# A change to a kernel

A Trainium2 kernel in Tile. Each change is traced through the code before it is run; then its result is given, and at the end why.

## The inputs

From the reference program:

~~~python
kernel_name = 'mk_conv_preact_d4_conv_nchw64_d0df46'
~~~

The reference program's inputs, by name, type and shape:

~~~text
x: float32 [4, 64, 256, 256]
L0_conv_w_in: float32 [384, 64]
L0_conv_w_dw: float32 [384, 1, 3, 3]
L0_conv_fft_filter: float32 [384, 1, 1, 8, 5]
L0_conv_w_out: float32 [64, 192]
L1_conv_kernel: float32 [64, 64, 3, 3]
L2_conv_core: float32 [64, 64, 1, 1]
L2_conv_periphery: float32 [8]
L2_conv_threshold: float32 [1]
L2_conv_scale: float32 [1]
L3_conv_weights1: float32 [64, 64, 16, 16, 2]
L3_conv_weights2: float32 [64, 64, 16, 16, 2]
~~~

## The kernel

This version passes the check below. Parts that the changes do not touch are left out, as marked.

~~~python
from contextlib import ExitStack
from itertools import count
import numpy as np
import concourse.bass as bass
import concourse.tile as tile
from concourse import mybir
from concourse._compat import with_exitstack
F32 = mybir.dt.float32
U32 = mybir.dt.uint32
AF = mybir.ActivationFunctionType
ALU = mybir.AluOpType
PSUM = bass.MemoryType.PSUM
DRAM = bass.MemoryType.DRAM
C = 64
HID = 192
PATCH = 8
# ... lines 17 to 41 left out
def _fno_dft(H, W):
    m = MODES
    kh = np.concatenate([np.arange(m), np.arange(-m, 0)])
    kw = np.arange(m)
    ah = 2 * np.pi * np.outer(np.arange(H), kh) / H
    eh = np.stack([np.cos(ah), -np.sin(ah)], -1).reshape(128, H // 128, 4 * m)
    aw = 2 * np.pi * np.outer(np.arange(W), kw) / W
    cw, sw = np.cos(aw), np.sin(aw)
    ew = np.stack([np.concatenate([cw, -sw], 1), np.concatenate([sw, cw], 1)], 1)
    ew = ew.reshape(W // 128, 128, 2, 2 * m)
    ei = np.stack([np.cos(ah), -np.sin(ah)], 0).transpose(2, 0, 1)
    ei = ei.reshape(2, m, 2, H).transpose(2, 1, 0, 3).reshape(2 * m, 2, H)
    ck = np.where(kw == 0, 1.0, 2.0)[:, None] / (H * W)
    iw = np.concatenate([ck * cw.T, -ck * sw.T], 0)
    return eh, ew, ei, np.concatenate([iw] * 4, 0)
def _constants(H, W):
    eh, ew, ei, iw = _fno_dft(H, W)
# ... lines 59 to 63 left out
    half = np.arange(128) // C
    ones = half[:, None] == half[None, :]
    g32 = (np.arange(128) % 32) // (C // GROUPS)
    avg32 = (g32[:, None] == g32[None, :]) / np.sum(g32 == 0)
    chan = np.arange(128) % C
    sel32 = np.stack([np.arange(128)[:, None] + 32 * k == chan[None, :] for k in range(2)], 1)
    sel32[32:] = False
    out = {
        "c_ident": np.eye(128), "c_avg32": avg32, "c_sel32": sel32, "c_kext": _patch_kernel(), "c_avg": avg, "c_avgp": avgp, "c_avgx": avgx,
        "c_ones": ones, "c_eh": eh, "c_ew": ew, "c_ei": ei, "c_iw": iw,
    }
    return {k: np.ascontiguousarray(v, dtype=np.float32) for k, v in out.items()}
def _layouts(i):
# ... lines 77 to 83 stand in the diff
        "x": a["x"],
        "w_in": a["L0_conv_w_in"][by_block].T,
        "w_dw": a["L0_conv_w_dw"].reshape(2 * HID, 9)[order].reshape(3, 128, 9).transpose(1, 0, 2),
        "filt": a["L0_conv_fft_filter"].reshape(2 * HID, 40)[order].T,
        "w_out": a["L0_conv_w_out"].T[by_class],
        "k3": a["L1_conv_kernel"].transpose(1, 2, 3, 0),
        "core": a["L2_conv_core"].reshape(C, C).T,
        "peri": np.broadcast_to(a["L2_conv_periphery"], (128, 8)),
# ... lines 92 to 98 left out
class _Net:
    def __init__(self, ctx, tc, a):
        self.tc, self.nc, self.a = tc, tc.nc, a
        self.B, _, self.H, self.W = a["x"].shape
        nc = self.nc
        cp = self.cp = ctx.enter_context(tc.tile_pool(name="const", bufs=1))
        self.sp = ctx.enter_context(tc.tile_pool(name="stat", bufs=2))
        dp = ctx.enter_context(tc.tile_pool(name="scratch", bufs=1, space=DRAM))
        self.xs = [
# ... lines 108 to 116 stand in the diff
        self.r = [cp.tile([128, self.B], F32, name=f"r{n}") for n in range(4)]
        self.nb = [cp.tile([128, self.B], F32, name=f"nb{n}") for n in range(4)]
    def load(self, name, pool=None):
        src = self.a[name]
        t = (pool or self.cp).tile(list(src.shape), F32, name=f"sb_{name}")
        self.nc.sync.dma_start(t, src)
        return t
    def after(self, dma, ins):
        why = mybir.DependencyInfo(mybir.DependencyClass.Sync, mybir.DependencyReason.DATA)
        self.tc.add_manual_dep(dma.ins, ins.ins.name, why, reason="pace")
    def slot(self, k, name):
        return self.slots.tile([128, 11, self.W + 2], F32, tag=f"y{k}", name=name)
    def next_norms(self):
        for parts in list(self.norms):
# ... lines 131 to 137 stand in the diff
    def sums_parts(self, n, b, acc, c, size):
        nc, sp = self.nc, self.sp
        def aggregate(mv):
            t = sp.tile([128, 2], F32, tag="sums", name=f"sums{n}_{b}")
            nc.vector.tensor_reduce(t, acc.rearrange("p k s -> p s k"), mybir.AxisListType.X, ALU.add)
            nc.vector.tensor_scalar(t, t, 1.0 / size, None, ALU.mult)
            nc.vector.tensor_copy(mv[:, 0:1], t[:, 0:1])
            d = sp.tile([128, 1], F32, tag="sumd", name=f"sumd{n}_{b}")
# ... lines 146 to 149 left out
    def group_norm_parts(self, n, b, bst, avg=None):
        same, moved = avg or (self.avg, self.avg)
        nc, sp = self.nc, self.sp
        mv = sp.tile([128, 2], F32, tag="mv", name=f"mv{n}_{b}")
        if callable(bst):
            bst(mv)
        else:
            nc.vector.bn_aggr(mv, bst.rearrange("p n s -> p (n s)"))
        yield
        ps = self.small(f"gn{n}_{b}")
        nc.tensor.matmul(ps[:, 0:1], same, mv[:, 0:1], start=True, stop=True)
        if moved is not same:
            nc.tensor.matmul(ps[:, 1:2], moved, mv[:, 0:1], start=True, stop=True)
        gm = sp.tile([128, 1], F32, tag="gm", name=f"gm{n}_{b}")
        nc.vector.tensor_copy(gm, ps[:, 0:1])
        d = sp.tile([128, 1], F32, tag="gd", name=f"gd{n}_{b}")
        nc.vector.tensor_sub(d, mv[:, 0:1], gm)
        q = sp.tile([128, 1], F32, tag="gq", name=f"gq{n}_{b}")
        nc.vector.scalar_tensor_tensor(q, d, d, mv[:, 1:2], ALU.mult, ALU.add)
        if moved is not same:
# ... lines 170 to 173 left out
        v = sp.tile([128, 1], F32, tag="gv", name=f"gvs{n}_{b}")
# ... lines 175 to 178 left out
    def group_norm32_parts(self, n, b, bst):
        nc, sp, avg, sel = self.nc, self.sp, self.avg32, self.sel32
        mv = sp.tile([128, 2, 2], F32, tag="mv2", name=f"mv{n}_{b}")
        for k in range(2):
            nc.vector.bn_aggr(mv[:, k, :], bst[:, k].rearrange("p n s -> p (n s)"))
        yield
        ps = self.small(f"gn{n}_{b}")
        nc.tensor.matmul(ps[:, 0:2], avg, mv[:, :, 0], start=True, stop=True)
        rn = sp.tile([128, 2, 2], F32, tag="rn2", name=f"rn{n}_{b}")
        gm = sp.tile([128, 2], F32, tag="gm2", name=f"gm{n}_{b}")
        nc.vector.tensor_copy(gm, ps[:, 0:2])
        d = sp.tile([128, 2], F32, tag="gd2", name=f"gd{n}_{b}")
# ... lines 191 to 196 left out
        v = sp.tile([128, 2], F32, tag="gv2", name=f"gvs{n}_{b}")
# ... lines 198 to 207 left out
    def normalize(self, dst, src, n, b, p0=0, p1=128):
# ... lines 209 to 211 left out
    def layer0(self, dst):
        with ExitStack() as ctx:
            self._layer0(ctx, dst)
    def _layer0(self, ctx, dst):
        tc, nc, a, B, H, W = self.tc, self.nc, self.a, self.B, self.H, self.W
        pool = lambda name, bufs, **k: ctx.enter_context(tc.tile_pool(name=name, bufs=bufs, **k))
        pp = pool("l0p", 1, space=PSUM)
        turn = count()
        def quad(name):
            return pp.tile([128, 4, 512], F32, tag=f"p{next(turn) % 2}", name=name)
        self.small = lambda name: quad(name)[:, 0, :]
        P = PATCH
        HW2 = W // 2
        NP = H // P
        HC = W // P // 2 + 1
        CW = 2 * HC
        NJ = H // 8
        Q = 32
        NC = 112
        PB = HID // 4
        NR = 11
        L = CW * NR
        NG = PB // 4
        halves = [slice(0, C), slice(C, 128)]
        quarters = [slice(k * Q, (k + 1) * Q) for k in range(4)]
        blocks = [(b, i0) for b in range(B) for i0 in range(-1, NP, NR)]
# ... lines 238 to 244 stand in the diff
        src_t = a["x"].rearrange("b c (j s r) w -> b c j s r w", r=4, s=2)
        def input_stats(t, k, bst):
            tf = t.rearrange("p r w -> p (r w)")
            n = 4 * W // 512
            for i in range(n):
                nc.vector.bn_stats(bst[:, k * n + i, :], tf[:, i * 512 : (i + 1) * 512])
        new_bst0 = lambda b: self.sp.tile([128, NJ * 4 * W // 512, 6], F32, tag="bst0", name=f"bst0_{b}")
        ctx_a = ExitStack()
        p_a = ctx_a.enter_context(tc.tile_pool(name="l0a", bufs=1))
        p_s = ctx_a.enter_context(tc.tile_pool(name="l0as", bufs=7))
        filt, kext = self.load("filt", p_a), self.load("c_kext", p_a)
        wdw = self.load("w_dw", p_a)
        tab = p_a.tile([128, 6, 5, 225], F32, name="tab")
        kx = p_a.tile([128, 17, 17], F32, name="kx")
        def tables(t):
# ... lines 260 to 262 left out
            at = lambda y, x: kx[:, y : y + 15, x : x + 15]
            for y in range(3):
                w = lambda x: wdw[:, t, 3 * y + x : 3 * y + x + 1]
                o = lambda c: tab[:, y, c].rearrange("p (u v) -> p u v", v=15)
                nc.vector.tensor_scalar(o(0), at(y, 0), w(0), None, ALU.mult)
                nc.vector.tensor_scalar(o(1), at(y, 2), w(2), None, ALU.mult)
                nc.vector.scalar_tensor_tensor(o(2), at(y, 1), w(1), o(0), ALU.mult, ALU.add)
                nc.vector.scalar_tensor_tensor(o(3), at(y, 1), w(1), o(1), ALU.mult, ALU.add)
                nc.vector.scalar_tensor_tensor(o(4), at(y, 2), w(2), o(2), ALU.mult, ALU.add)
# ... lines 272 to 275 left out
        ROWS = {"own": {6: 3, 7: 0}, "next": {6: 2, 7: 4}}
        COLS = {"own": {6: 2, 7: 0}, "next": {6: 1, 7: 3}}
        def pieces():
# ... lines 279 to 281 left out
            for base, rk, ck in ((32, "own", "own"), (96, "own", "next"), (112, "next", "own"), (140, "next", "next")):
# ... lines 283 to 293 left out
        def weights(t, copies):
            for hh in range(2):
# ... lines 296 to 305 left out
                    if n == 1:
                        d = d.rearrange("p a b c -> p a (b c)")
                    copies[k % len(copies)](d, s)
                for h in range(2):
                    for k, cols in ((0, [(0, 0, C), (C, 96, NC - C)]), (1, [(0, Q, NC)])):
                        for n0, c0, n in cols:
                            nc.gpsimd.dma_start(
# ... lines 313 to 321 stand in the diff
            (blocks[p][0], blocks[p][1] + t) for t in range(NR + 1) if 0 <= blocks[p][1] + t < NP
        ]
        def load_x(row, p_x=p_x):
            b, i = row
            x0[row] = p_x.tile([128, P, HW2], F32, tag="x", name=f"x0_{b}_{i}")
            for s in range(2):
                nc.sync.dma_start(x0[row][halves[s]], a["x"][b, :, P * i : P * i + P, s * HW2 : (s + 1) * HW2])
        def normalize_x(row):
            b, i = row
            xn = xns[row] = p_xn.tile([128, HW2 // P, P, P], F32, tag="xn", name=f"xn_{b}_{i}")
            self.normalize(
                xn.rearrange("p m r w -> p r m w"), x0.pop(row).rearrange("p r (m w) -> p r m w", w=P), 0, b
            )
        E1, O1, O2, E2 = 0, HC, 1, HC
        def expand(p, kb, t):
            b, i0 = blocks[p]
            ps = quad(f"psu_{p}_{kb}_{t}")
            xn = xns[b, i0 + t]
# ... lines 340 to 361 stand in the diff
                return
            w = wl[j] = p_w.tile([128, 2, 4, NC], F32, tag="w", name=f"w_{j}")
            nc.sync.dma_start(
                w, wts[k // 8][:, :, :, 4 * (k % 8) : 4 * (k % 8) + 4].rearrange("h i k c n -> (h i) k c n")
            )
        UNITS = ((64, 16, 0, 1), (80, 28, 1, 0), (108, 4, 1, 1))
        def cells(h, c, down, right):
            v = u[halves[h], c]
            o, step = (((E1, O1 - E1), (O1, E1 + 1 - O1)), ((E2, O2 - E2), (O2, E2 + 1 - O2)))[h][right]
            return bass.AP(
                tensor=v.tensor, offset=v.offset + down * CW + o, ap=[v.ap[0], [CW, NR], [step, 2], [1, HC]]
            )
        def convolve(p, kb, g):
            ps = quad(f"pc_{p}_{kb}_{g}")
            G = NG * kb + g
            w = wl[p * (HID // 8) + G // 2]
            out = lambda lo, m, k, h: ps[lo : lo + m, 2 * k + h, 0:L].rearrange("p (i x j) -> p i x j", i=NR, x=2)
            for k in range(2):
                for c in range(2):
                    for h in range(2):
                        nc.tensor.matmul(
                            out(C * c, C, k, h), w[halves[h], k, 2 * (G % 2) + c, 0:C], cells(h, 4 * g + 2 * k + c, 0, 0),
                            start=True, stop=False, tile_position=(h * C, c * C), skip_group_check=True,
                        )
            for n, (c0, m, down, right) in enumerate(UNITS):
                for k in range(2):
                    for c in range(2):
                        q = C * c + Q * (1 - k)
                        for h in range(2):
                            nc.tensor.matmul(
                                out(q, m, k, h), w[halves[h], k, 2 * (G % 2) + c, c0 : c0 + m],
                                cells(h, 4 * g + 2 * k + c, down, right),
                                start=False, stop=(n == 2), tile_position=(h * C, q), skip_group_check=True,
                            )
            h = p_h.tile([128, 2, L], F32, tag="h", name=f"h_{p}_{kb}_{g}")
# ... lines 397 to 399 left out
            if p not in gs:
                gs[p] = p_g.tile([2, HID // 2, 2 * Q, L], F32, tag="g", name=f"g_{p}")
            nc.gpsimd.dma_start(gs[p][:, 2 * G : 2 * G + 2].rearrange("k c p l -> (c p) k l"), h)
# ... lines 403 to 408 left out
        def rows_in(p, r):
            b, i0 = blocks[p]
            lo, hi = (max(0, -i0), NR) if r < P - 1 else (0, min(NR, NP - 1 - i0))
            return lo, hi, i0 + lo + (r == P - 1), (r + 1) % P
        def load_g(p, r, half):
            pools, queues = sources[p == NB - 1], (nc.sync, (nc.sync, nc.scalar)[p == NB - 1])
            g1 = pools[0].tile([128, 4, L], F32, tag="g1", name=f"g1_{p}_{r}_{half}")
            g6 = pools[1].tile([128, 2, L], F32, tag="g6", name=f"g6_{p}_{r}_{half}")
            loads[p, r, half] = g1, g6
            q0 = 4 * half
            for x, p0, q, n in planes(r):
                part = lambda lo, m: (max(q, lo), min(q + n, lo + m))
                for k in range(2):
                    at = (x ^ k) * Q + p0 - q
                    lo, hi = part(q0, 4)
                    if lo < hi:
                        queues[k].dma_start(g1[halves[k], lo - q0 : hi - q0], gs[p][k, 0:C, at + lo : at + hi])
                    for s in range(2):
                        lo, hi = part(q0 + 2 * s, 2)
                        if lo < hi:
                            queues[k].dma_start(
                                g6[quarters[2 * s + k], lo - q0 - 2 * s : hi - q0 - 2 * s],
                                gs[p][k, C : HID // 2, at + lo : at + hi],
                            )
        def load_r(p, r):
            lo, hi, j0, rr = rows_in(p, r)
            rt = rts[p, r] = sources[p == NB - 1][2].tile([128, NR, HW2], F32, tag="r", name=f"r_{p}_{r}")[:, 0 : hi - lo]
            for s in range(2):
# ... lines 437 to 454 stand in the diff
                o, d = at(2 * bank), at(2 * bank + 1) - at(2 * bank)
                return bass.AP(
                    tensor=g.tensor, offset=g.offset + lo * CW + o, ap=[g.ap[0], [L + d, 2], [CW, m], [1, 8]]
                )
# ... lines 459 to 485 stand in the diff
                bst1[b] = (self.stats_tile(f"bst1_{b}", 72), count())
            bst, slot = bst1[b]
            for k in range(0, m, 4):
                v = rt[:, k : min(k + 4, m)].rearrange("p i w -> p (i w)")
                nc.vector.bn_stats(bst[:, next(slot), :], v)
            if p % NI == NI - 1 and r == P - 1:
                self.norms.append(self.group_norm_parts(1, b, bst))
            for s in range(2):
                nc.gpsimd.dma_start(xr(dst[b])[rr][:, j0 : j0 + m, s * HW2 : (s + 1) * HW2], rt[halves[s]])
        def load_stats(b, j):
            t = st[b, j] = p_x.tile([128, 4, W], F32, tag="x", name=f"st{b}_{j}")
            for s in range(2):
                nc.sync.dma_start(t[halves[s]], src_t[b, :, j, s])
        def next_stats(b, j):
            if b not in bst0s:
                bst0s[b] = new_bst0(b)
            input_stats(st.pop((b, j)), j, bst0s[b])
            if j == NJ - 1:
                self.norms.append(self.group_norm_parts(0, b, bst0s.pop(b)))
# ... lines 505 to 509 left out
        with ordered:
            bst0 = new_bst0(0)
            flat = a["x"][0].rearrange("c (s h) w -> (c s) (h w)", s=2)
            avgs = [self.load(name, p_a) for name in ("c_avgp", "c_avgx")]
# ... lines 514 to 519 left out
            for s in range(2):
                nc.sync.dma_start(win[halves[s]], a["w_in"].rearrange("c (k n) -> c k n", k=4))
                nc.sync.dma_start(wo6[halves[s]], a["w_out"][128:HID])
            nc.sync.dma_start(wo1, a["w_out"][0:128])
            for k in range(7):
                first_stats(k)
            copies = [nc.scalar.copy, nc.gpsimd.tensor_copy, nc.scalar.copy]
            for k in range(NJ):
                if k % 10 == 0 and k < 30:
                    tables(k // 10)
                    weights(k // 10, copies)
                input_stats(parts.pop(k), k, bst0)
                first_stats(k + 7)
            rows = rows_of(0)
            for row in rows[:7]:
# ... lines 535 to 541 stand in the diff
                normalize_x(row)
            ctx_a.close()
            p_1, p_6 = (pool(n, 2, side="right") for n in ("l0g1", "l0g6"))
            p_r = pool("l0r", 2, side="right")
            ctx_u = ExitStack()
            u = ctx_u.enter_context(tc.tile_pool(name="l0u", bufs=1))
            u = u.tile([128, PB, (NR + 1) * CW + 2], F32, name="u")
            sources = [[p_1, p_6, p_r]]
            rows_u = u[:, :, 0 : (NR + 1) * CW].rearrange("p c (t w) -> p c t w", w=CW)
            lo, hi = halves
            nc.gpsimd.memset(rows_u[lo, :, :, E1], 0.0)
            nc.gpsimd.memset(rows_u[lo, :, :, O1 + HC - 1], 0.0)
            nc.gpsimd.memset(rows_u[hi, :, :, 0], 0.0)
# ... lines 555 to 577 stand in the diff
                    break
                b, i0 = blocks[p]
                rows = rows_of(p)
                after = rows_of(p + 1) if p + 1 < NB else []
                fresh = [row for row in after if row not in xns]
                for t in (0, NR):
                    if not 0 <= i0 + t < NP:
                        nc.gpsimd.memset(rows_u[:, :, t], 0.0)
                nk = [] if b + 1 >= B else list(range(p % NI * NJ // NI, (p % NI + 1) * NJ // NI))
                loaded = []
                for kb in range(4):
# ... lines 589 to 602 stand in the diff
                                if len(loaded) == 2 or not nk:
                                    for k in loaded[: 1 if nk else 2]:
                                        next_stats(b + 1, loaded.pop(0))
                                if nk:
                                    k = nk.pop(0)
                                    load_stats(b + 1, k)
                                    loaded.append(k)
                            if kb == 2 and g == NG - 1:
# ... lines 611 to 617 left out
                for row in rows:
                    if row not in after:
                        xns.pop(row)
    def layer1(self, src, dst):
        with ExitStack() as ctx:
            self._layer1(ctx, src, dst)
    def _layer1(self, ctx, src, dst):
        tc, nc, a, B, H, W = self.tc, self.nc, self.a, self.B, self.H, self.W
        pool = lambda name, bufs, **k: ctx.enter_context(tc.tile_pool(name=name, bufs=bufs, **k))
        cp, p_t = pool("l1c", 1), pool("l1t", 2)
        p_s, p_o, pp = pool("l1s", 2), pool("l1o", 3), pool("l1p", 1, space=PSUM)
        p_i = pool("l1i", 2)
        turn = count()
        def pair(name):
            return pp.tile([128, 2, 512], F32, tag=f"p{next(turn) % 4}", name=name)
# ... lines 633 to 635 left out
        halves = [slice(0, C), slice(C, 128)]
        xns = [self.slot(2, f"xn1_{k}")[:, 0:10] for k in range(2)]
        for t in xns:
            nc.gpsimd.memset(t[:, :, 0 : W + 2 : W1], 0.0)
        its = [(b, r0) for b in range(B) for r0 in range(0, H, 16)]
        NI = len(its)
        xt, ts, ms, sums, outs, acc, folded = ({} for _ in range(7))
        def load(n):
            if n >= NI:
                return
            b, r0 = its[n]
            x = xt[n] = self.slot(n % 2, f"x1_{n}")[:, 0:10, 0:W]
            for s in range(2):
                top = r0 + 8 * s - 1
                i0, i1 = max(0, -top), min(10, H - top)
                nc.sync.dma_start(x[halves[s], i0:i1], src[b][:, top + i0 : top + i1, :])
        for n in range(3):
            load(n)
        wk = cp.tile([128, 3, 3, C], F32, name="wk")
        for s in range(2):
            nc.sync.dma_start(wk[halves[s]], a["k3"])
        gs = [wk[:, 0]] + [cp.tile([128, 3, C], F32, name=f"wg{k}") for k in range(2)] + [wk[:, 2]]
        side = cp.tile([128, 3, C], F32, name="wside")
        nc.vector.tensor_add(side, wk[:, 0], wk[:, 2])
        for g, op in ((gs[1], nc.vector.tensor_add), (gs[2], nc.vector.tensor_sub)):
            op(g, side, wk[:, 1])
            nc.vector.tensor_scalar(g, g, 0.5, None, ALU.mult)
        half = cp.tile([128, C], F32, name="half")
        for s in range(2):
            nc.vector.tensor_scalar(half[halves[s]], self.ident[halves[s], halves[s]], 0.5, None, ALU.mult)
        junk = cp.tile([128, 2, 4, W], F32, name="junk")
        def fold(b):
# ... lines 668 to 672 left out
            nc.vector.scalar_tensor_tensor(w[:, 0], half, t[:, 0:1], gs[1][:, 1], ALU.mult, ALU.add)
            nc.vector.tensor_scalar(w[:, 1], half, t[:, 0:1], None, ALU.mult)
            nc.vector.tensor_sub(w[:, 1], gs[2][:, 1], w[:, 1])
            folded[b] = t[:, 1:2], w
        def normalize(n):
# ... lines 678 to 680 left out
            x, xn = xt.pop(n), xns[n % 2]
            i0, i1 = 0, 10
            if r0 == 0:
                i0 = 1
                fold(b)
                nc.gpsimd.memset(xn[0:C, 0, 1:W1], 0.0)
                self.normalize(xn[C:128, 0, 1:W1], x[C:128, 0], 1, b, C, 128)
            if r0 + 16 == H:
                i1 = 9
                nc.gpsimd.memset(xn[C:128, 9, 1:W1], 0.0)
                self.normalize(xn[0:C, 9, 1:W1], x[0:C, 9], 1, b, 0, C)
            self.normalize(xn[:, i0:i1, 1:W1], x[:, i0:i1], 1, b)
        def transform(n, *which):
            if n >= NI:
                return
            xn = xns[n % 2]
            if n not in ts:
                ts[n] = p_t.tile([128, 4, 4, W + 2], F32, tag="t", name=f"t_{n}")
            d = [xn[:, k : k + 7 : 2] for k in range(4)]
# ... lines 700 to 707 left out
        def product(n, i):
            m = ms[n, i] = pair(f"m{i}_{n}")
            w = [gs[i][:, dx] for dx in range(3)]
            if i in (1, 2):
                w[1] = folded[its[n][0]][1][:, i - 1]
            for dx in range(3):
                for s in range(2):
                    for j in range(2):
                        nc.tensor.matmul(
                            rows2(m)[halves[j], s], w[dx][halves[s]],
                            ts[n][halves[s], i, 2 * j : 2 * j + 2, dx : dx + W],
                            start=(dx == 0), stop=(dx == 2),
                        )
        def fetch(n):
            t = sums[n, 1] = p_s.tile([128, 2, 512], F32, tag="s1", name=f"s1_{n}")
            nc.scalar.activation(t, ms.pop((n, 1)), AF.Identity, bias=folded[its[n][0]][0])
        def middle(n):
            m1, m2 = sums.pop((n, 1)), ms.pop((n, 2))
# ... lines 726 to 728 left out
        def result(n, i):
# ... lines 730 to 732 left out
            nc.vector.tensor_add(
                outs[n][:, :, r : r + 3 : 2], rows2(ms.pop((n, i))), rows2(sums.pop((n, i)))
            )
        def finish(n):
# ... lines 737 to 739 left out
            o = outs.pop(n)
            k = r0 // 16
            if k == 0:
                acc[b] = self.sp.tile([128, H // 16, 2], F32, tag="acc", name=f"acc_{b}")
            nc.scalar.activation(junk, o, AF.Identity, accum_out=acc[b][:, k, 0:1])
            if k == 0:
                acc["c", b] = self.sp.tile([128, 1], F32, tag="accc", name=f"accc_{b}")
# ... lines 747 to 749 left out
            for j in range(2):
                nc.gpsimd.dma_start(v[j], o[halves[j]])
            if r0 + 16 == H:
                self.norms.append(self.sums_parts(2, b, acc.pop(b), acc.pop(("c", b)), H * W // 2))
# ... lines 754 to 757 left out
        ):
# ... lines 759 to 761 left out
            for n in range(NI):
                load(n + 3)
# ... lines 764 to 775 left out
                self.next_norms()
                ts.pop(n)
            finish(NI - 1)
    def layer2(self, src, dst):
        with ExitStack() as ctx:
            self._layer2(ctx, src, dst)
    def _layer2(self, ctx, src, dst):
        tc, nc, a, B, H, W = self.tc, self.nc, self.a, self.B, self.H, self.W
        pool = lambda name, bufs, **k: ctx.enter_context(tc.tile_pool(name=name, bufs=bufs, **k))
        cp, p_q = pool("l2c", 1), pool("l2q", 5)
        p_z, p_m, p_s, p_r = pool("l2z", 1), pool("l2m", 2), pool("l2s", 4), pool("l2r", 3)
        p_d, pp = pool("l2d", 1), pool("l2p", 1, space=PSUM)
        turn = count()
        def pair(name):
            return pp.tile([128, 2, 512], F32, tag=f"p{next(turn) % 4}", name=name)
        self.small = lambda name: pair(name)[:, 0, :]
        rows2 = lambda t: t.rearrange("p z (r w) -> p z r w", r=2)
        Q = 32
        W1 = W + 1
        halves = [slice(0, C), slice(C, 128)]
        quarters = [slice(k * Q, (k + 1) * Q) for k in range(4)]
        z = p_z.tile([128, 2, 10, W + 2], F32, name="z")
        its = [(b, r0) for b in range(B) for r0 in range(0, H, 32)]
        NI = len(its)
        xt, xn, rt, q, masks, sels, po, bst = ({} for _ in range(8))
        def load(n, g, s, ins=None):
            if n >= NI:
                return
            b, r0 = its[n]
            if s == 0:
                xt[n, g] = self.slot(((2 * n + g) % 3) % 2, f"x2_{n}_{g}")[:, 0:10, 0:W]
            top = r0 + 16 * g + 8 * s - 1
            i0, i1 = max(0, -top), min(10, H - top)
            d = nc.sync.dma_start(xt[n, g][halves[s], i0:i1], src[b][:, top + i0 : top + i1, :])
            if ins:
                self.after(d, ins)
        for n, g in ((0, 0), (0, 1), (1, 0)):
            for s in range(2):
                load(n, g, s)
        xns = [self.slot(k, f"xn2_{i}")[:, 0:10] for i, k in enumerate((2, 2, 1))]
        for t in xns + [z[:, 0], z[:, 1]]:
            nc.gpsimd.memset(t[:, :, 0 : W + 2 : W1], 0.0)
        ones = cp.tile([128, Q], F32, name="ones")
        nc.vector.memset(ones, 1.0)
        peri, thr, scl = self.load("peri", cp), self.load("thr", cp), self.load("scl", cp)
        nthr = cp.tile([128, 1], F32, name="nthr")
        nc.vector.tensor_scalar(nthr, thr, -1.0, None, ALU.mult)
        wc = cp.tile([128, C], F32, name="wc")
        for s in range(2):
            nc.sync.dma_start(wc[halves[s]], a["core"])
        eye = cp.tile([128, Q], F32, name="eye2")
        nc.vector.tensor_copy(eye, self.ident[:, 0:Q])
        for k in range(1, 4):
            nc.vector.tensor_add(eye, eye, self.ident[:, k * Q : (k + 1) * Q])
        wp = cp.tile([128, 8, Q], F32, name="wp")
# ... lines 831 to 833 left out
        def outer(t, n, h, j):
            b, r0 = its[n]
            v = t[b].rearrange("(q p) (g x) w -> p g q (x w)", q=2, g=H // 16)
            g0, x0 = r0 // 16, (8 * h + 2 * j) * W
            return v[:, g0 : g0 + 2, :, x0 : x0 + 2 * W]
        def load_r(n, h, g, ins=None):
            if n >= NI:
                return
            if g == 0:
                rt[n, h] = p_r.tile([128, 2, 2, 2 * W], F32, tag="r", name=f"r2_{n}_{h}")
            for j in range(4):
                d = nc.sync.dma_start(rt[n, h][quarters[j], g], outer(src, n, h, j)[:, g])
                if ins:
                    self.after(d, ins)
        def normalize(n, g):
# ... lines 849 to 851 left out
            x = xt.pop((n, g))
            t = xn[n, g] = xns[(2 * n + g) % 3]
# ... lines 854 to 878 left out
        def divergence(n, g, loads={}):
# ... lines 880 to 917 left out
        def tap(ps, w, n, h, dy, dx, **flags):
            for g in range(2):
                for k in range(2):
                    i = 2 * g + k
                    for j in range(4):
                        ins = nc.tensor.matmul(
                            rows2(ps[g])[quarters[j], k], w[quarters[i]],
                            z[quarters[i], h, 2 * j + dy : 2 * j + dy + 2, dx : dx + W],
                            tile_position=(i * Q, j * Q), **flags,
# ... lines 927 to 934 left out
        def periphery(n, h, loads={}):
# ... lines 936 to 966 left out
        ):
# ... lines 968 to 975 left out
            for s in range(2):
                load(1, 1, s)
            for g in range(2):
                load_r(0, 0, g)
                normalize(1, g)
            for n in range(NI):
                centre(n, 0)
                periphery(n, 0, {1: [(load, (n + 2, 0, 0))], 4: [(load, (n + 2, 0, 1))]})
# ... lines 984 to 986 left out
                self.next_norms()
                divergence(n + 1, 0, {0: [(load, (n + 2, 1, 0))], 4: [(load, (n + 2, 1, 1))]})
# ... lines 989 to 991 left out
                self.next_norms()
                centre(n, 1)
                periphery(n, 1, {0: [(load_r, (n, 1, 0))], 3: [(load_r, (n, 1, 1))]})
# ... lines 995 to 999 left out
                self.next_norms()
                convolve(n + 1)
                differ(n + 1, 1, 3)
                divergence(n + 1, 1, {1: [(load_r, (n + 1, 0, 0))], 5: [(load_r, (n + 1, 0, 1))]})
# ... lines 1004 to 1010 left out
                for h in range(2):
                    rt.pop((n, h))
                for g in range(2):
                    masks.pop((n, g), None)
                    xn.pop((n, g), None)
    def layer3(self, src, dst):
        with ExitStack() as ctx:
            self._layer3(ctx, src, dst)
    def _layer3(self, ctx, src, dst):
        tc, nc, a, B, H, W = self.tc, self.nc, self.a, self.B, self.H, self.W
        pool = lambda c, name, bufs, **k: c.enter_context(tc.tile_pool(name=name, bufs=bufs, **k))
        M = MODES
        NH, NW = H // 128, W // 128
        CC, NK = 4, 2
        NX, NY = 8, 5
        turn = count()
        def load(b, c0, name, x=None):
            if x is None:
                k = next(turn) % NX
                if k < 6:
                    x = self.slot(k % 3, name).rearrange("p r w -> p (r w)")[:, 0 : CC * NH * W]
                    x = x.rearrange("p (c n w) -> p c n w", c=CC, n=NH)
                else:
                    x = p_k.tile([128, CC, NH, W], F32, tag="k", name=name)
            nc.sync.dma_start(
                x.rearrange("p c n w -> p c (n w)"),
                src[b][c0 : c0 + CC].rearrange("c (p n) w -> p c (n w)", n=NH),
            )
            return x
        p_k, p_b = pool(ctx, "l3k", NX - 6), pool(ctx, "l3b", 2)
# ... lines 1041 to 1043 left out
        def load_again(i, pool=None):
# ... lines 1045 to 1052 left out
            again[i] = load(b, c0, name, x)
        first = {c0: load(0, c0, f"x3_0_{c0}") for c0 in range(0, NX * CC, CC)}
        cp = pool(ctx, "l3c", 1)
        eh = self.load("c_eh", cp)
        ew = cp.tile([128, NW, 2, 2 * M], F32, name="ew")
        nc.sync.dma_start(ew, a["c_ew"].rearrange("n p r f -> p n r f"))
        ei, iw = self.load("c_ei", cp), self.load("c_iw", cp)
        xm = cp.tile([128, 2, M, M, 2, B], F32, name="xm")
        om = cp.tile([128, M, B, 3, M], F32, name="om")
        halves = [slice(0, C), slice(C, 128)]
        with ExitStack() as c2:
            p_w = pool(c2, "l3w", 2)
# ... lines 1065 to 1069 left out
            def load_w(k0):
                wt = wts[k0] = p_w.tile([128, 2, NK, M * C], F32, tag="w", name=f"wt_{k0}")
                nc.sync.dma_start(wt, a["wf"][:, :, k0 : k0 + NK])
            NG = C // CC
            ahs, ms, xws = {}, {}, {}
            ah_of = lambda b, n: ahs[b][n].rearrange("p (s g k r) c -> p g r k s c", s=2, g=4, k=4)
            def along_h(b, c0):
                x = first.pop(c0, None) if b == 0 else None
                x = xs[b, c0] = x or load(b, c0, f"x3_{b}_{c0}")
                ps = ps_a.tile([128, 2, W], F32, tag="a", name=f"psa_{b}_{c0}")
                for n in range(NH):
                    for j in range(2):
                        nc.tensor.matmul(
                            ps[halves[j]], eh[:, n, :], x[:, 2 * j : 2 * j + 2, n, :],
# ... lines 1084 to 1086 left out
                nc.scalar.copy(m, ps)
            def turned(b, c0):
                if c0 == 0:
                    ahs[b] = [p_b.tile([128, 4 * M, C], F32, tag="b", name=f"ah_{b}_{n}") for n in range(NW)]
                m = ms.pop((b, c0))
                pt = ps_t.tile([128, NW, 2, 2, 4 * M], F32, tag="t", name=f"psat_{b}_{c0}")
                for n in range(NW):
                    for k in range(2):
                        nc.tensor.transpose(
                            pt[:, n, k].rearrange("p j f -> p (j f)"), m[:, k, n * 128 : (n + 1) * 128], self.ident
# ... lines 1097 to 1101 left out
                if c0 % 16 == 0:
                    self.next_norms()
            def along_w(b):
                psx = ps_x.tile([128, 4, 128], F32, tag="x", name=f"psx_{b}")
                for n in range(NW):
                    for ri in range(2):
                        for g in range(4):
                            nc.tensor.matmul(
# ... lines 1110 to 1112 left out
                                tile_position=(0, 32 * g),
                            )
                xw = xws[b] = p_a.tile([128, 4, 128], F32, tag="m", name=f"xw_{b}")
                nc.scalar.copy(xw, psx)
            def spread(b):
                ahs.pop(b)
                xw = xws.pop(b)
                pxt = ps_x.tile([128, 2, 4, 4, 2 * M], F32, tag="xt", name=f"psxt_{b}")
                for s in range(2):
                    for k in range(4):
                        for h in halves:
                            nc.tensor.matmul(
                                pxt[h, s, :, k], xw[:, k, s * C : (s + 1) * C], self.ident, start=True, stop=True
                            )
                r, nb = self.r[3][:, b : b + 1], self.nb[3][:, b : b + 1]
                up, low = halves
# ... lines 1129 to 1134 left out
                for k, h in enumerate(halves):
                    dc = xm[h, 0, 0, 0, k, b : b + 1]
                    nc.vector.scalar_tensor_tensor(dc, nb[h], float(H * W), dc, ALU.mult, ALU.add)
# ... lines 1138 to 1142 left out
            ):
                for i in range(len(groups) + 2):
                    if i < len(groups):
                        along_h(*groups[i])
                    b, k = divmod(i - 1, NG)
# ... lines 1148 to 1153 left out
                    if i % NG == NG - 1 and i // NG in (1, 2):
                        load_w((i // NG - 1) * NK)
                for i in range(NX, NX + 4):
                    load_again(i)
            for k0 in range(0, M, NK):
                if k0 + NK < M and k0 > 0:
                    load_w(k0 + NK)
# ... lines 1161 to 1163 left out
                for k in range(NK):
                    for kw in range(M):
                        for s in range(2):
                            nc.tensor.matmul(
                                ps[halves[s], k, kw].rearrange("p r b -> p (r b)"),
# ... lines 1169 to 1171 left out
                for k in range(NK):
                    nc.scalar.copy(om[:, :, :, 0:2, k0 + k], ps[:, k].rearrange("p w r b -> p w b r"))
                    nc.vector.tensor_scalar(om[:, :, :, 2, k0 + k], ps[:, k, :, 0, :], -1.0, None, ALU.mult)
        with ExitStack() as c2:
# ... lines 1176 to 1179 left out
            def modes(b):
                tm = p_tm.tile([2 * M, 128, 2, M], F32, tag="t", name=f"tm_{b}")
                for ri in range(2):
                    for k0 in range(0, M, 4):
                        ps = ps_t.tile([2 * M, 4, 128], F32, tag="t", name=f"pst_{b}_{ri}_{k0}")
                        for k in range(4):
                            nc.tensor.transpose(ps[:, k, :], om[:, k0 + k, b, ri : ri + 2].rearrange("p r k -> p (r k)"), self.ident)
# ... lines 1187 to 1190 left out
            for i, (b, c0) in enumerate(parts):
# ... lines 1192 to 1196 left out
                else:
                    if i not in again:
                        load_again(i, p_x2)
                    x = again.pop(i)
                for o0 in range(c0, c0 + CC, 4):
                    psz = ps_z.tile([128, H], F32, tag="z", name=f"psz_{b}_{o0}")
# ... lines 1203 to 1208 left out
                    nc.scalar.copy(z.rearrange("p n h -> p h n"), psz.rearrange("p (h n) -> p h n", n=NH))
                    for o in range(4):
                        q = slice(32 * o, 32 * o + 32)
                        psy = ps_y.tile([128, NH, W], F32, tag="y", name=f"psy3_{b}_{o0}_{o}")
                        for n in range(NH):
                            nc.tensor.matmul(
                                psy[:, n, :], z[q, n], iw[q, :], start=True, stop=True,
                                tile_position=(32 * o, 0),
                            )
                        xo = x[:, o0 - c0 + o]
                        nc.vector.tensor_add(xo, xo, psy)
                nc.gpsimd.dma_start(
                    dst[b, c0 : c0 + CC].rearrange("c (p n) w -> p c (n w)", n=NH),
                    x.rearrange("p c n w -> p c (n w)"),
                )
@with_exitstack
def kernel_body(ctx: ExitStack, tc: tile.TileContext, a, out):
# ... lines 1226 to 1231 stand in the diff
    net.layer3(x3, out)
def kernel(**inputs):
    import concourse.bacc as bacc
    from concourse.bass_utils import run_bass_kernel_spmd
    B, _, H, W = inputs["x"].shape
    data = {**_layouts(inputs), **_constants(H, W)}
    nc = bacc.Bacc("TRN2", target_bir_lowering=False, num_devices=1)
# ... lines 1239 to 1242 left out
    out = nc.dram_tensor("out_0_dram", (B, C, H, W), F32, kind="ExternalOutput").ap()
# ... lines 1244 to 1247 left out
~~~

## The check

Each version is built for the chip and then run in the instruction-level simulator with its race detector on. The run must end, and the outputs must be finite and agree with the reference within bounds. A version can fail by a data race, a semaphore race, a deadlock, NaN or inf, wrong values, a read of memory that it has not written, or a refusal by the build. The simulator fills memory that was never written with NaN and refuses most reads of bytes that still belong to an earlier tile. Tile gives a tile its slot at its first write; tiles of one tag take their slots in the order in which the code first writes them, while other ready work may be reordered; a deadlock over slots is found when the kernel is built.

## Change 1, to the kernel above

~~~diff
--- before.py
+++ after.py
@@ -77,7 +77,7 @@
     turn = np.arange(HID).reshape(-1, 2, 2).transpose(1, 0, 2).reshape(2, 3, 32)
     order = np.stack([turn, HID + turn]).transpose(2, 0, 1, 3).ravel()
     n = HID // 4
-    by_block = np.concatenate([np.r_[k : k + n, HID + k : HID + k + n, k : k + n] for k in range(0, HID, n)])
+    by_block = np.concatenate([np.r_[k : k + n, HID + k : HID + k + n] for k in range(0, HID, n)])
     by_class = np.concatenate([turn[:, 0:2].ravel(), turn[:, 2].ravel()])
     a = {k: np.asarray(v) for k, v in i.items()}
     out = {
@@ -108,9 +108,7 @@
             [dp.tile([C, self.H, self.W], F32, tag=f"x{n}_{b}", name=f"x{n}_{b}") for b in range(self.B)]
             for n in (1, 2, 3)
         ]
-        self.ident = self.load("c_ident")
         self.avg = self.load("c_avg")
-        self.avg32, self.sel32 = self.load("c_avg32"), self.load("c_sel32")
         self.norms = []
         self.mhalf = cp.tile([128, 1], F32, name="mhalf")
         nc.vector.memset(self.mhalf, -0.5)
@@ -131,7 +129,7 @@
             if next(parts, self) is self:
                 self.norms.remove(parts)
     def stats_tile(self, name, n):
-        return self.sp.tile([128, self.H // 2, 6], F32, tag="bst", name=name)[:, 0:n]
+        return self.sp.tile([128, 72, 6], F32, tag="bst", name=name)[:, 0:n]
     def group_norm(self, *args):
         for _ in self.group_norm_parts(*args):
             pass
@@ -238,7 +236,7 @@
         NB, NI = len(blocks), len(blocks) // B
         cp = pool("l0c", 1)
         p_xn, p_x = pool("l0xn", NR + 1), pool("l0x", 4)
-        p_w, p_h = pool("l0w", 3), pool("l0h", 4)
+        p_w, p_h = pool("l0w", 4), pool("l0h", 4)
         dr = ctx.enter_context(tc.tile_pool(name="l0d", bufs=1, space=DRAM))
         p_g = ctx.enter_context(tc.tile_pool(name="l0g", bufs=2, space=DRAM))
         wts = [dr.tile([2, 64, 2, Q, NC], F32, name=f"wt{t}") for t in range(HID // C)]
@@ -313,9 +311,9 @@
                                 wts[t][h, 32 * hh : 32 * hh + 32, k, :, n0 : n0 + n].rearrange("i c n -> c i n"),
                                 T[quarters[2 * h + k], :, :, c0 : c0 + n].rearrange("p a b n -> p (a b) n"),
                             )
-        xns, x0, wl, st, gs, bst0s, bst1, loads, rts = ({} for _ in range(9))
+        xns, x0, wl, st, gs, bst0s, bst1, loads, rts, pos = ({} for _ in range(10))
         xr = lambda v: v.rearrange("c (i r) w -> r c i w", r=P)
-        win = cp.tile([128, 4, 3 * PB], F32, name="win")
+        win = cp.tile([128, 4, 2 * PB], F32, name="win")
         wo1 = cp.tile([128, C], F32, name="wo1")
         wo6 = cp.tile([128, C], F32, name="wo6")
         rows_of = lambda p: [
@@ -340,22 +338,18 @@
             for k in range(2):
                 for m in range(4):
                     for s in range(2):
-                        for odd in range(2):
-                            nc.tensor.matmul(
-                                ps[halves[1 - odd], 2 * s + k, 2 * PB * m : 2 * PB * (m + 1)],
-                                xn[halves[s], 2 * (4 * k + m) + odd].rearrange("p r w -> p (r w)"),
-                                win[halves[s], kb, PB * (1 - odd) : PB * (3 - odd)], start=True, stop=True,
-                            )
+                        nc.tensor.matmul(
+                            ps[:, 2 * s + k, 2 * PB * m : 2 * PB * (m + 1)],
+                            xn[halves[s], 2 * (4 * k + m) : 2 * (4 * k + m) + 2].rearrange("p n r w -> p (n r w)"),
+                            win[halves[s], kb], start=True, stop=True,
+                        )
             v = ps[:, :, 0 : 8 * PB].rearrange("p s (m c) -> p c s m", m=4)
-            n = 4 * 4
-            at = lambda h, o: u[h, :, t * CW + o : t * CW + o + n].rearrange("p c (s m) -> p c s m", s=4)
-            first, second = v[:, 0:PB], v[:, PB : 2 * PB]
-            nc.scalar.copy(at(slice(0, 128), 1), first)
+            at = lambda h, o: u[h, :, t * CW + o : t * CW + o + 16].rearrange("p c (s m) -> p c s m", s=4)
             lo, hi = halves
-            k = PB * 7 // 12
-            nc.scalar.copy(at(hi, E2 + 1)[:, 0:k], second[lo, 0:k])
-            nc.vector.tensor_copy(at(lo, O1), second[hi])
-            nc.vector.tensor_copy(at(hi, E2 + 1)[:, k:], second[lo, k:])
+            nc.scalar.copy(at(lo, O1), v[lo, 0:PB])
+            nc.vector.tensor_copy(at(lo, E1 + 1), v[hi, 0:PB])
+            nc.scalar.copy(at(hi, O2), v[lo, PB:])
+            nc.vector.tensor_copy(at(hi, E2 + 1), v[hi, PB:])
         def load_w(j):
             p, k = divmod(j, HID // 8)
             if p >= NB:
@@ -437,18 +431,18 @@
                 nc.sync.dma_start(
                     rt[halves[s]], xr(a["x"][blocks[p][0]])[rr][:, j0 : j0 + hi - lo, s * HW2 : (s + 1) * HW2]
                 )
-        def load_unit(p, r):
-            if p < 0 or p >= NB:
-                return
-            load_r(p, r)
-            for half in range(2):
+        def load_half(p, r, half):
+            if 0 <= p < NB and r < P:
+                if half == 0:
+                    load_r(p, r)
                 load_g(p, r, half)
-        def project(p, r):
+        def project(p, r, half):
             b, i0 = blocks[p]
             lo, hi, j0, rr = rows_in(p, r)
             m = hi - lo
-            po = quad(f"po_{p}_{r}")
-            rt = rts.pop((p, r))
+            if half == 0:
+                pos[p, r] = quad(f"po_{p}_{r}")
+            po, rt = pos[p, r], rts[p, r]
             n = m * 16
             def moving(g, bank, s, x):
                 at = lambda q: (O1 + 8 * s, E1 + 1 + 8 * s)[x] if q < 7 else (E1 + 8 * s, O1 + 8 * s)[x]
@@ -459,27 +453,30 @@
             out = lambda bank, s, x: po[halves[s], bank, 0 : 2 * n].rearrange(
                 "p (q i j x) -> p x q i j", q=2, i=m, x=2
             )[:, x]
-            for half in range(2):
-                g1, g6 = loads.pop((p, r, half))
+            g1, g6 = loads.pop((p, r, half))
+            for k in range(2):
+                for x in range(2):
+                    for s in range(2):
+                        nc.tensor.matmul(
+                            out(2 * half + k, s, x), wo1, moving(g1[:, 2 * k], 2 * half + k, s, x),
+                            start=(x == 0), stop=False, skip_group_check=True,
+                        )
+            for x in range(2):
                 for k in range(2):
-                    for x in range(2):
-                        for s in range(2):
-                            nc.tensor.matmul(
-                                out(2 * half + k, s, x), wo1, moving(g1[:, 2 * k], 2 * half + k, s, x),
-                                start=(x == 0), stop=False, skip_group_check=True,
-                            )
-                for x in range(2):
-                    for k in range(2):
-                        for s in range(2):
-                            nc.tensor.matmul(
-                                out(2 * half + k, s, x), wo6[halves[k]],
-                                moving(g6[halves[k], 0], 2 * half + k, s, x),
-                                start=False, stop=True, tile_position=(k * C, s * C), skip_group_check=True,
-                            )
+                    for s in range(2):
+                        nc.tensor.matmul(
+                            out(2 * half + k, s, x), wo6[halves[k]],
+                            moving(g6[halves[k], 0], 2 * half + k, s, x),
+                            start=False, stop=True, tile_position=(k * C, s * C), skip_group_check=True,
+                        )
             rv = rt.rearrange("p i (j w) -> p w (i j)", w=P)
             pv = po[:, :, 0 : 2 * n].rearrange("p b (k n) -> p b k n", k=2)
-            v = rv[:, 1:7].rearrange("p (b k) n -> p b k n", k=2)
-            nc.vector.tensor_add(v, v, pv[:, 0:3])
+            if half == 0:
+                v = rv[:, 1:5].rearrange("p (b k) n -> p b k n", k=2)
+                nc.vector.tensor_add(v, v, pv[:, 0:2])
+                return
+            v = rv[:, 5:7]
+            nc.vector.tensor_add(v, v, pv[:, 2])
             v = bass.AP(tensor=rv.tensor, offset=rv.offset + 7, ap=[rv.ap[0], [-7, 2], rv.ap[2]])
             nc.vector.tensor_add(v, v, pv[:, 3])
             if b not in bst1:
@@ -535,7 +532,7 @@
                 load_x(row, p_s)
             for row in rows[7:11]:
                 load_x(row)
-            for j in range(2):
+            for j in range(3):
                 load_w(j)
             self.group_norm(0, 0, bst0, avgs)
             for k, row in enumerate(rows):
@@ -555,23 +552,22 @@
             nc.gpsimd.memset(rows_u[hi, :, :, E2], 0.0)
             nc.gpsimd.memset(u[:, :, (NR + 1) * CW :], 0.0)
             for p in range(NB + 1):
-                units = iter(range(P if p > 0 else 0))
+                units = iter([(r, half) for r in range(P) for half in range(2)] if p > 0 else [])
                 ahead = 1
                 if p == NB:
                     ctx_u.close()
                     sources.append([pool("l0g1e", 6), pool("l0g6e", 6), pool("l0re", 3)])
                     ahead = 3
                 for r in range(ahead):
-                    load_unit(p - 1, r)
+                    for half in range(2):
+                        load_half(p - 1, r, half)
                 def unit():
-                    r = next(units, None)
-                    if r is None:
-                        return
-                    project(p - 1, r)
-                    if r + ahead < P:
-                        load_unit(p - 1, r + ahead)
+                    at = next(units, None)
+                    if at:
+                        project(p - 1, *at)
+                        load_half(p - 1, at[0] + ahead, at[1])
                 if p == NB:
-                    for r in range(P):
+                    for k in range(2 * P):
                         unit()
                     while self.norms:
                         self.next_norms()
@@ -589,14 +585,16 @@
                     for t in range(NR + 1):
                         if 0 <= i0 + t < NP:
                             expand(p, kb, t)
-                    unit()
+                        if t in ((8, 9) if kb == 0 else (4, 5, 9, 11)):
+                            unit()
                     for g in range(NG):
                         G = NG * kb + g
                         if g % 2 == 0:
-                            load_w(p * (HID // 8) + G // 2 + 2)
+                            load_w(p * (HID // 8) + G // 2 + 3)
                         convolve(p, kb, g)
-                        self.next_norms()
-                        if g == NG // 2:
+                        if 2 <= g < 10:
+                            self.next_norms()
+                        if kb == 0 and g in (5, 6):
                             unit()
                         if kb < 3:
                             if g % 3 == 0:
@@ -1226,6 +1224,8 @@
     net = _Net(ctx, tc, a)
     x1, x2, x3 = net.xs
     net.layer0(x1)
+    late = ctx.enter_context(tc.tile_pool(name="late", bufs=1))
+    net.ident, net.avg32, net.sel32 = (net.load(name, late) for name in ("c_ident", "c_avg32", "c_sel32"))
     net.slots = ctx.enter_context(tc.tile_pool(name="slot", bufs=2))
     net.layer1(x1, x2)
     net.layer2(x2, x3)
~~~

### Trace

1. Hunks in order.
 - `by_block`: the third group of rows goes, so `w_in` is [64, 384].
 - `c_ident`, `c_avg32` and `c_sel32` leave the const pool.
 - `stats_tile`: H // 2 slots become 72.
 - `l0w`: 3 bufs become 4.
 - `pos` is added; `win` is [128, 4, 2 * PB].
 - `expand`: one matmul per (k, m, s) over two patches, and four new copies.
 - `load_unit` becomes `load_half`; `project` takes a half, and `pos[p, r]` keeps a PSUM quad (tag p0 or p1) over two calls.
 - Three weight tiles are preloaded, and the prefetch distance is 3.
 - Units are placed at t in (8, 9) or (4, 5, 9, 11), and after g 5 and 6; norms run at 2 <= g < 10.
 - Pool `late` reloads three constants after layer0.

2. Sizes. `np.concatenate([iw] * 4, 0)` has to fill 128 rows for quarter slices, so MODES = 16. The constant 72 fits H = W = 256: three blocks per image, 8 values of r, and m of 10 or 11 cut into three chunks gives 72 slots. Then HW2 = 128, NP = 32, HC = 17, CW = 34, PB = 48, NG = 12, L = 374, and i0 = -1, 10, 21.

3. Does `expand` still put each class in its place? Before, even patches went to the high half with [B, A] and odd ones to the low half with [A, B]. `first` therefore gave u[lo, 1] = A odd and u[hi, 1] = B even; `second` gave u[lo, 17] = A even and u[hi, 18] = B odd. Now the stationary operand is 2 patches x 64 = 128 columns, even ones on partitions 0..63 and odd ones on 64..127, with moving columns [A, B]. The copies give O1 = 17 in lo from A even, E1 + 1 = 1 in lo from A odd, O2 = 1 in hi from B even, and E2 + 1 = 18 in hi from B odd. All four agree. Output columns run to 4 x 96 = 384 of a 512-column bank, and s picks the bank, so two row tiles never share one. The `win` DMA is [64, 4, 96] on both sides.

4. Weights. Preload takes j = 0, 1, 2. At G = 0, `load_w(0 + 3)` makes four live tiles against bufs 4. At G = 2, j = 4 takes the slot of j = 0, whose readers G = 0 and 1 are already issued. The last trips return on `p >= NB`. Closed.

5. Space. Growth is 2*4*112*4 = 3584 bytes. What leaves layer0 is 512 + 512 + 1024 for the constants, 56*24*2 = 2688 for stats and 768 for `win`, 5504 in all. `late` returns 2048 bytes to later layers, which keep the 2688 saved. No growth.

6. Does anyone read `self.ident`, `avg32` or `sel32` before `late`? Printed layer0 lines use `self.avg` and `avgs`; the readers are in layers 1 to 3 and `group_norm32_parts`. Each load is a tracked DMA before those reads. Some layer0 lines are left out, as is layer2's call of `stats_tile`; layer2's count from `rt` is 4 x 16 = 64 chunks per image, below 72.

7. `project` arithmetic. Half 0 writes banks 0 and 1 and adds `pv[:, 0:2]` to `rv[:, 1:5]`, both [p, 2, 2, n]. Half 1 writes banks 2 and 3, adds `pv[:, 2]` to `rv[:, 5:7]`, then bank 3 to columns 7 and 0. That covers the old columns 1..6 plus 7 and 0. In each bank x = 0 starts the group, and x = 1 finds its bits clear and overwrites other columns; the Trainium skill's PSUM page says first_mm clears bits over the whole bank in the written quadrants, not data. `wo6` then accumulates.

8. Unit count per block: kb 0 has 2 in the expand loop and 2 at g = 5, 6; kb 1..3 have 4 each. 4 + 12 = 16 = 2 * P. All project calls happen. Epilogue loads: `load_r(r + 3)` with three bufs waits for `project(r, 1)`, whose own loads were issued earlier on the queue; SP can wait while PE and VectorE proceed.

9. PSUM slots. `quad` alternates `tag=f"p{next(turn) % 2}"` in a pool with bufs 1; each tile is four banks, so two quads fill all eight. `pos[p, r] = quad(...)` is now open from half 0 to half 1. How many quads are requested in between?
 - kb 0, t = 8 then 9: po has tag a, `expand` 9 takes b, then half 1. One quad in between.
 - kb 0, g = 5 then 6: `convolve` 6 takes b. A norm's `small` could add one, but norms queued late in the previous block pass their small-quad stage at kb 3.
 - kb 1, t = 4 then 5: `expand` 5 only.
 - kb 1, t = 9 then 11: po has tag a, `expand` 10 takes b, `expand` 11 takes a again, and `project(..., 1)` comes only after it.

10. Is `expand` 11 really issued there? For p = 1, i0 = 10, i0 + t = 21 < 32, so it is. For i0 = 21, t = 11 gives 32 and is skipped, leaving one quad. With p = 0 there are no units. So the first meeting is p = 1, kb = 1, project(0, 2, ...).

11. What follows? The first matmul of `expand` 11 must wait until po is released. po is released after half 1's matmuls and the two adds reading banks 2 and 3. Those stand later in code than `expand` 11. On PE in program order, the matmul waits on the slot while the half-1 matmuls queue behind it. The Trainium skill's TensorE page says matmuls stay in program order and only weight loads move ahead, so the chip cannot unpick that. The cycle is PE waiting for VectorE's add, VectorE for PE's half-1 matmul.

12. Could scheduling lift half 1 ahead? Its operands `g1`, `g6` and `rt` were requested before half 0, so it has no data dependency on `expand` 11, and free reordering would break the cycle. The body runs under `with ordered:`, whose definition is left out; the name suggests instructions kept in code order on the engines. Under that the cycle stands.

13. Weighing. Layout, weights, space and arithmetic close. The one place that does not is the quad held over t = 9 to 11, where two quads are taken in a two-slot rotation. If order is kept, the build finds a slot deadlock; if half 1 may be lifted, the version passes. The forecast is a deadlock, with the left-out definition of `ordered` as the main doubt.

Verdict before the run: it deadlocks (chance of passing: 36 in 100).

### Result

The version deadlocked.

~~~text
DeadlockException: Deadlock detected!
Tile psu_1_1_11_4750 (needed by I-4751, InstMatmult from kernel.py::341) is waiting for a slot of tag 'p0' of pool 'l0p' (bufs=1); all of that tag's slots are held by po_0_3_4700.
Tile g1_0_4_1_4794 (needed by I-4796, InstDMACopy from kernel.py::419) is waiting for a slot of tag 'g1' of pool 'l0g1' (bufs=2); all of that tag's slots are held by g1_0_3_1_4606, g1_0_4_0_4721.
If the tiles on a line above must be live at the same time, raise bufs= for their tag or give some of them another tag.
  line 1244, in kernel: with tile.TileContext(nc) as tc:
~~~

## Trying a fix

Steps 9 to 11 found this: psu_1_1_11 is `expand` 11 of p = 1, kb = 1, and the holder po_0_3 is r = 3, not step 10's `project(0, 2, ...)`. The g1_0_4_1 line is a consequence, since g1_0_3_1 awaits the same half 1.

~~~diff
--- before.py
+++ after.py
@@ -586,5 +586,5 @@
                         if 0 <= i0 + t < NP:
                             expand(p, kb, t)
-                        if t in ((8, 9) if kb == 0 else (4, 5, 9, 11)):
+                        if t in ((8, 9) if kb == 0 else (4, 5, 9, 10)):
                             unit()
                     for g in range(NG):
~~~

With half 1 at t = 10, only `expand` 10 takes a quad while po is open, and `expand` 11 comes after po's last readers. The same holds for kb 2 and 3, and the count stays 4 + 12 = 16. The remaining risk is a norm's `small` between g 5 and 6, or a fault in left-out lines; norms should have passed that stage by kb 3, so a pass is likely. Chance of passing: 88 in 100.

The patched version read memory that it had not written, or went out of bounds.

~~~text
RuntimeError: Attempt to read data for sbuf tensor nb0_83 (id: 12) accessed memory that's uninitialized
~~~

### A second try, on top of the first

The build now passes, so the first fault is gone and one it hid shows. nb0 holds norm 0's per-image bias, and its column for image b + 1 comes from `group_norm_parts(0, b + 1)`. In the last block of an image `nk` has 32 - 21 = 11 entries, against 12 slots (kb 0 to 2, g 0, 3, 6, 9). Slot 11 loads the last one, and slot 12, kb 2 and g 9, runs `next_stats` twice and appends the norm, after that g's `next_norms`. `if 2 <= g < 10:` drops the next calls: kb 2 at g 10, 11 and kb 3 at g 0, 1. The left-out lines after `if kb == 2 and g == NG - 1:` likely normalize the new image's rows there or early in kb 3, so traced before the writes. Those calls must return; kb 2 and 3 hold no quad across g.

~~~diff
--- before.py
+++ after.py
@@ -593,5 +593,5 @@
                             load_w(p * (HID // 8) + G // 2 + 3)
                         convolve(p, kb, g)
-                        if 2 <= g < 10:
+                        if kb > 1 or 2 <= g < 10:
                             self.next_norms()
                         if kb == 0 and g in (5, 6):
~~~

From kb 2 on, `next_norms` runs at each g as in the passing kernel, so norm 0 gets its former calls before rows of the next image are normalized. A `small` quad there meets no open po, because units of kb 2 and 3 stand in the expand loop. Norm 1, appended at kb 3, t = 10, also ends within kb 3. What remains is a fault in left-out lines or wrong values that the halt hid. Chance of passing: 88 in 100.

The patched version passed the check.

The run confirms that the two patches together pass, though the patched version was not run on a chip. It cures both faults, at the cost of the change's norm window in kb 2 and 3 and of the spacing between t = 9 and 11. The second cause guessed at the left-out lines after g 11. No run tested g 0, 1 and 10 singly. A `small` at g 6, kb 0 would still fall between two halves.

## Why change 1 failed

Slots: where tags with bufs 1 rotate, no more slots may be requested between a tile's first write and its last read, in code order, than the rotation has left, if the engine that waits for the slot keeps code order and the held tile still needs work that it issues behind the request. With two tags and bufs 1, one other quad fits between the halves. This comes from `quad` and the order of the calls. The old kernel opened and finished `po` within one `project` call, which protected the same rotation.

Norms: a generator in `self.norms` advances only when `next_norms` is called, so the instructions that write its results exist only after enough calls. A reader traced earlier has no producer to wait for, and Tile cannot add one. The old kernel called `next_norms` at each g, so the calls after `next_stats` came before the rows of the next image were normalized. The window removed calls at that end. That calls were missing is borne out by the run; how many were needed, and which reader came first, rests on left-out lines.

On a chip. The build stops while the instructions are being ordered, so no program exists and nothing reaches a chip.

The trace in hindsight. Steps 9 to 11 decided the deadlock: two expands between the halves, the second back on the held tag, first at p = 1, kb = 1.

Step 10 is false in "project(0, 2, ...)": kb 0 uses r = 0 and 1, t = 4 and 5 of kb 1 use r = 2, and t = 9 opens r = 3.

Step 12's doubt is settled: half 1 was not lifted ahead of `expand` 11. The step rested on the left-out `ordered` and its name.

Step 13 is false in "The one place that does not". Step 1 listed the norm window, but no step asked whether norm 0 of the next image still finishes before its reader. The deadlock, found at the build, hid that read; the patched version mends both. Step 6 rested partly on left-out layer0 and layer2 lines.

To carry over. When a change splits work on one PSUM tile over two calls, count that tile and every request to the rotating tags between its first write and last read, in each schedule position; where the tags have bufs 1 and the order of the instructions is kept, the count may not exceed the number of tags. When it thins the calls that advance a generator, count the calls left between its queueing and the first reader of its result.
